# A change to a kernel

A Trainium2 kernel in raw Bass. Each change is traced through the code before it is run; then its result is given, and at the end why.

## The inputs

The reference program's inputs, by name, type and shape:

~~~text
L0_attn_hidden_states: float32 [32, 256, 128]
L0_attn_Wq: float32 [128, 128]
L0_attn_bq: float32 [128]
L0_attn_Wk: float32 [128, 128]
L0_attn_bk: float32 [128]
L0_attn_Wv: float32 [128, 128]
L0_attn_bv: float32 [128]
L0_attn_rel_bias: float32 [32, 16]
L0_ffn_w_up: float32 [512, 128]
L0_ffn_w_down: float32 [128, 512]
L1_attn_w_attn: float32 [128, 384]
L1_attn_b_attn: float32 [384]
L1_attn_w_proj: float32 [128, 128]
L1_attn_b_proj: float32 [128]
L1_ffn_Wr: float32 [128, 8]
L1_ffn_W1: float32 [8, 128, 512]
L1_ffn_b1: float32 [8, 512]
L1_ffn_W2: float32 [8, 512, 128]
L1_ffn_b2: float32 [8, 128]
L2_attn_W_in: float32 [512, 128]
L2_attn_conv_w: float32 [256, 1, 4]
L2_attn_conv_b: float32 [256]
L2_attn_W_x: float32 [96, 256]
L2_attn_W_dt: float32 [256, 64]
L2_attn_b_dt: float32 [256]
L2_attn_log_A: float32 [256, 16]
L2_attn_D_param: float32 [256]
L2_attn_W_out: float32 [128, 256]
L2_attn_ln_w: float32 [128]
L2_attn_ln_b: float32 [128]
L2_ffn_router_weight: float32 [32, 128]
L2_ffn_e_score_bias: float32 [32]
L2_ffn_gate_up_proj: float32 [32, 128, 128]
L2_ffn_down_proj: float32 [32, 128, 64]
L2_ffn_shared_gate_w: float32 [128, 128]
L2_ffn_shared_up_w: float32 [128, 128]
L2_ffn_shared_down_w: float32 [128, 128]
L3_attn_Wz: float32 [128, 128]
L3_attn_bz: float32 [128]
L3_attn_Wh: float32 [128, 128]
L3_attn_bh: float32 [128]
L3_attn_swish_beta: float32 []
L3_attn_ln_gamma: float32 [128]
L3_attn_ln_beta: float32 [128]
L3_ffn_U1: float32 [128, 32]
L3_ffn_V1: float32 [32, 512]
L3_ffn_b1: float32 [512]
L3_ffn_U2: float32 [512, 32]
L3_ffn_V2: float32 [32, 128]
L3_ffn_b2: float32 [128]
~~~

## The kernel

This version passes the check below. Parts that the changes do not touch are left out, as marked.

~~~python
import math
from contextlib import ExitStack
import numpy as np
import concourse.bass as bass
from concourse import mybir
F32 = mybir.dt.float32
BF16 = mybir.dt.bfloat16
HOST_BF16 = mybir.dt.np(BF16)
ALU = mybir.AluOpType
ACT = mybir.ActivationFunctionType
AX = mybir.AxisListType
P = 128
B, S, D = 32, 256, 128
TILES = B * S // P
TB = S // P
H, DH = 16, 8
EPS = 1e-5
def wait(eng, sem, value):
    if not isinstance(value, int) or value > 0:
        eng.wait_ge(sem, value)
def waits(eng, *pairs):
    pairs = [(sem, v if isinstance(v, int) else eng.snap(v)) for sem, v in pairs]
    for sem, v in pairs:
        wait(eng, sem, v)
# ... lines 25 to 28 left out
    def sb(self, name, shape, dt=F32):
        return self.ctx.enter_context(self.nc.sbuf_tensor(f"{self.name}_{name}", shape, dt))
# ... lines 31 to 39 left out
def norm_factors(nc, res, name, then=None):
    st, mean, rstd, rstd2 = res["stats"], res["mean"], res["rstd"], res["rstd2"]
    with ExitStack() as ctx:
        sc = Scope(nc, ctx, name)
# ... lines 44 to 85 left out
def straight(eng, step, n, lead, back=0):
# ... lines 87 to 91 left out
ATT_BUF, ATT_PARTS = 4, 3
def attention_buffers(nc, ctx, a):
    sc = Scope(nc, ctx, "att")
    held = {"Qp": [sc.sb(f"Qp{i}", [P, H, S], BF16) for i in range(ATT_BUF)],
            "Kp": [sc.sb(f"Kp{i}", [P, H, S], BF16) for i in range(ATT_BUF)],
            "V": [sc.sb(f"V{i}", [P, TB, H, 32]) for i in range(ATT_BUF)],
            "wu": sc.sb("wu", [P, 4, P]), "wd": sc.sb("wd", [P, 4, P])}
    shapes = {"wqkv": [P, 3, P], "bqk": [P, 2], "bv": [P, P], "wproj": [P, P], "bproj": [1, P]}
    held["second"] = {n: sc.sb(n, shape) for n, shape in shapes.items()}
    held["second"].update({n: sc.sb(n, [P, P], BF16) for n in ("maskq", "maskk")})
    held["sources"] = {"wqkv": a["L1_qkv"], "bqk": a["L1_bqk"], "bv": a["L1_bv"], "wproj": a["L1_attn_w_proj"],
                       "bproj": a["L1_bproj"], "maskq": a["c_maskq"], "maskk": a["c_maskk"]}
    held["second_loaded"] = sc.sem("second_loaded")
    return held
# ... lines 106 to 112 stand in the diff
    K0Q, K1Q = S, (P if causal else S)
    with ExitStack() as ctx:
        sc = Scope(nc, ctx, name)
        bqs = sc.sb("bqs", [P, 1])
        if causal:
            wqkv, bqk, bv, wproj, bproj, maskq, maskk = (
                held["second"][n] for n in "wqkv bqk bv wproj bproj maskq maskk".split())
        else:
            wqkv, bqk, bv = sc.sb("wqkv", [P, 3, P]), sc.sb("bqk", [P, 2]), sc.sb("bv", [P, P])
        xn = [sc.sb(f"xn{i}", [P, TB, D]) for i in range(2)]
        xnT = sc.sb("xnT", [P, S])
        qk32 = sc.sb("qk32", [P, 2 * S])
# ... lines 125 to 130 stand in the diff
        probs = sc.sb("Pr", [P, NP, 2 * S])
        Pr = [probs[:, i] for i in range(NP)]
        FROM = S - BAND
        osb = [sc.sb(f"osb{i}", [P, S]) for i in range(2)]
        rc = [sc.sb(f"rc{i}", [P, TB, 4]) for i in range(2)]
        prod = [sc.sb(f"prod{i}", [P, TB, 4, DH]) for i in range(2)]
        Sx = [sc.ps(f"Sx{i}", [P, 2 * S]) for i in range(2)]
        SA = [sc.ps(f"SA{i}", [P, 2 * S]) for i in range(2)]
        SB = sc.ps("SB", [P, 2 * S])
# ... lines 140 to 143 left out
        if causal:
# ... lines 145 to 147 left out
            bpart = [sc.sb(f"bpart{i}", [1, P], BF16) for i in range(NPART)]
            bparts, onesb = sc.sb("bparts", [NPART, P], BF16), sc.sb("onesb", [NPART, P], BF16)
        else:
            bmax = sc.sb("bmax", [P, H, BAND], BF16)
            bexp = sc.sb("bexp", [P, NPART, H, BAND], BF16)
            flip = sc.sb("flip", [P, P], BF16)
            band = sc.sb("band", [P, H, BAND])
            tmp, dif, var, nvar = (sc.sb(n, [P, TILES]) for n in ("tmp", "dif", "var", "nvar"))
# ... lines 156 to 162 stand in the diff
        LATE = 4
        BANDS = [range(h, min(h + 3, H)) for h in range(0, H, 3)]
        def slot(b, j):
            return (b + 2, j - LATE) if j >= LATE else (b + 1, j + 8 - LATE)
        SLOTS = 2 * NPART + 2
        packing = [nc.dram_tensor(f"{name}_packing{i}", [SLOTS, DH, H, S], BF16, kind="Internal").ap()
                   for i in range(2)]
        ROWS3 = NPART * DH
        ident, identb = res["ident"], res["identb"]
# ... lines 172 to 174 left out
        else:
# ... lines 176 to 179 left out
            bias = BiasSetup(nc, sc, w, bmax, bexp, BAND, [Sx[0], Sx[1], SA[0]], probs)
        def pair(bank, wd):
            return bank[:, 0:2 * wd].rearrange("p (u q) -> p u q", u=2)
        with nc.Block() as block:
            @block.sync
            def _(sp):
                def part_of_x(i):
                    t = slice(i * FIRST, (i + 1) * FIRST)
                    sp.dma_start(x[:, t], x_rows[:, t]).then_inc(x_in[i], 16)
                def constants(k, sem):
                    sp.wait_ge(s["k_cleared"], k + 1)
                    sp.dma_start(Kp[k][MROW:MROW + 2], w["krows"][0:2]).then_inc(sem, 16)
                    sp.dma_start(Kp[k][CROW:CROW + 6], w["krows"][2:8]).then_inc(sem, 16)
# ... lines 193 to 198 stand in the diff
                else:
# ... lines 200 to 205 stand in the diff
                        sp.dma_start(dst[:], w[n]).then_inc(s["tern_loaded"], 16)
                def step(b, k, a, x_, m, c, p):
                    if a:
                        kb = (k + 3) % BUF
                        dram = packing[kb % 2]
                        if not causal and b <= 0:
                            sp.wait_ge(s["cleared"], kb + 1)
                            sp.wait_ge(s["k_cleared"], kb + 1)
                        if causal and b == -1:
                            sp.wait_ge(s["bsplit"], 5)
                            for i in range(NPART):
                                sp.dma_start(bparts[i:i + 1], bpart[i][:]).then_inc(s["bplaced"], 16)
                        wait(sp, s["split_done"], b + 4)
                        sp.dma_start(dram[0:2 * NPART].rearrange("n e h q -> (e h) n q"),
                                     parts[:].rearrange("p c i q -> p (c i) q")).then_inc(s["written"], 16)
                        sp.dma_start(dram[2 * NPART:SLOTS].rearrange("n e h q -> (e h) n q"),
                                     parts[:, 1, 0:2, :]).then_inc(s["written"], 16)
# ... lines 223 to 228 stand in the diff
                                .then_inc(s["packed"], 16)
                            sp.dma_start(Kp[kb][r], dram[NPART + j:2 * NPART + j].rearrange("n e h q -> (n e) h q"))\
# ... lines 231 to 236 stand in the diff
                        constants(2, s["late_consts"])
                        constants(3, s["late_consts"])
                    if not causal and b == 4:
                        for n, t in held["second"].items():
                            sp.dma_start(t[:], held["sources"][n]).then_inc(held["second_loaded"], 16)
                run_steps(sp, step)
            @block.gpsimd
            def _(g):
                def clear():
                    for k in range(BUF):
# ... lines 247 to 251 left out
                        nc.gpsimd.memset(V[k][:, :, :, DH:DH + 1], 1.0).then_inc(s["ones"], 1)
# ... lines 253 to 273 left out
                def step(b, k, a, x_, m, c, p):
# ... lines 275 to 278 left out
                    bb = b + 3
                    wait(g, s["written"], 32 * bb)
                    wait(g, s["first_part"], bb + 1)
                    q2, r2 = (t[:].rearrange("p (c q) -> p c q", c=2) for t in (qk32, rest))
                    for out in (r2, parts[:, :, 1, :]):
# ... lines 284 to 289 stand in the diff
                run_steps(g, step)
            @block.scalar
            def _(act):
                if not causal:
                    bias.load(act)
                    act.dma_start(ident[:], res["ident_in"]).then_inc(s["idents"], 16)
                    act.dma_start(identb[:], res["identb_in"]).then_inc(s["idents"], 16)
# ... lines 297 to 313 left out
                def project(bb):
                    wait(act, s["xn_used"], bb + 1)
                    wait(act, s["v_mm"], bb)
                    nc.scalar.activation(xnT[:], TURN[:, 0:S], ACT.Copy).then_inc(s["xt_ready"], 1)
                def split(bb):
                    wait(act, s["qk_mm"], bb + 1)
                    wait(act, s["split_done"], bb)
                    wait(act, s["written"], 32 * bb)
# ... lines 322 to 325 left out
                    wait(act, s["qk_ev"], 2 * bb + 2)
                    nc.scalar.activation(parts[:, :, 0, :], qk32[:].rearrange("p (c q) -> p c q", c=2), ACT.Copy)\
                        .then_inc(s["first_part"], 1)
                def evac(b, c):
                    wait(act, s["pv_done"], 16 * b + 4 * c + 4)
                    wait(act, s["ot_mm"], 4 * b + c - 1)
                    nc.scalar.activation(osb[c % 2][:], O[c % 2][:, 0:S], ACT.Copy).then_inc(s["o_ev"], 1)
                def step(b, k, a, x_, m, c, p):
                    for j in range(8):
                        if c:
                            at = 2 * j % NP
                            wait(act, s["pv_done"], 16 * b + 2 * j + 2 - NP)
                            wait(act, s["sa_mm"] if causal else s["biased"], 8 * b + j + 1)
                            nc.scalar.activation(probs[:, at:at + 2, 0:K0Q], pair(SA[j % 2], K0Q), ACT.Exp)\
                                .then_inc(s["ea_done"], 1)
                            wait(act, s["sb_mm"], 8 * b + j + 1)
                            nc.scalar.activation(probs[:, at:at + 2, K0Q:K0Q + K1Q], pair(SB, K1Q), ACT.Exp)\
                                .then_inc(s["eb_done"], 1)
                        if m and j == LATE + 1:
                            kb = (k + 1) % BUF
                            wait(act, s["mt_mm"], b + 2)
                            wait(act, s["mpacked"], 16 * (b + 1))
                            nc.scalar.activation(mrow[kb % 2][:], mps[0:2 * H, :], ACT.Copy).then_inc(s["mrow_ready"], 1)
                            wait(act, s["mrow_ready"], b + 2)
                            act.dma_start(Qp[kb][MROW:MROW + 2, :, :], mrow[kb % 2][:, :]).then_inc(s["mpacked"], 16)
# ... lines 351 to 370 left out
            def _(v):
# ... lines 372 to 401 left out
                def split_bproj():
# ... lines 403 to 405 left out
                    nc.vector.tensor_tensor(brest[:], bproj[:], bpart[0][:], ALU.subtract).then_inc(s["bsplit"], 1)
                    v.wait_ge(s["bsplit"], 3)
# ... lines 408 to 413 stand in the diff
                if not causal:
                    nc.vector.memset(res["ones"][:], 1.0)
# ... lines 416 to 419 left out
                def finish(b, k, c):
# ... lines 421 to 424 left out
                    nc.vector.reciprocal(rc[q][:], o4[:, :, :, DH]).then_inc(s["cseq"], 1)
                    wait(v, s["cseq"], n + 1)
                    for t in range(TB):
                        dst = y[k % 2][:, t, 32 * c:32 * c + 32].rearrange("p (h e) -> p h e", h=4) if causal \
# ... lines 429 to 437 left out
                def add_band(b, j):
                    v.wait_ge(s["sa_mm"], 8 * b + j + 1)
                    near = pair(SA[j % 2], K0Q)[:, :, 0:BAND]
                    nc.vector.tensor_tensor(near, near, band[:, 2 * j:2 * j + 2], ALU.add).then_inc(s["biased"], 1)
                def split_maxima(bb, kb):
                    wait(v, s["red_done"], 16 * bb + 16)
                    wait(v, s["mt_mm"], bb - 1)
                    mp = mparts[kb]
                    nc.vector.tensor_scalar(mp[:, :, 0], Mx[kb][:], -1.0, None, ALU.mult).then_inc(s["mseq"], 1)
                    wait(v, s["mseq"], bb + 1)
                    nc.vector.scalar_tensor_tensor(out=mp[:, :, 1], in0=Mx[kb][:], scalar=-1.0, in1=mp[:, :, 0],
                                                   op0=ALU.mult, op1=ALU.subtract).then_inc(s["mp_ready"], 1)
                def step(b, k, a, x_, m, c, p):
                    if a:
                        bb = b + 3
                        wait(v, s["xn_used"], bb - 1)
# ... lines 454 to 458 left out
                    if not causal and b == -3:
                        bias.split(v)
                        v.wait_ge(s["ones"], BUF)
# ... lines 462 to 470 left out
                    for j in range(8):
                        bb, jj = slot(b, j)
                        if not causal and b == -1 and j == LATE:
                            for g, hs in enumerate(BANDS):
                                v.wait_ge(s["band_mm"], g + 1)
                                nc.vector.tensor_copy(band[:, hs[0]:hs[-1] + 1].rearrange("p h q -> p (h q)"),
                                                      SA[g % 2][:, 0:len(hs) * BAND]).then_inc(s["band_ev"], 1)
                            v.wait_ge(s["band_ev"], len(BANDS))
                        if c and not causal:
                            if j == 0:
                                add_band(b, 0)
# ... lines 482 to 493 stand in the diff
                        if c and j % 2 == 1 and j > 1:
                            finish(b, k, (j - 3) // 2)
                        if p and j == 1:
                            finish(b - 1, k + 3, 3)
                            if not causal:
                                wait(v, s["fin"], 4 * b)
                                for t in range(TB):
                                    nc.vector.bn_stats(stats[:, TB * (b - 1) + t, :], x[:, TB * (b - 1) + t, :])
                        if a and j == 5:
                            bb = b + 3
                            wait(v, s["v_mm"], bb + 1)
                            wait(v, s["pv_done"], 16 * (bb - 3))
                            for t in range(TB):
                                nc.vector.tensor_tensor(
                                    V[(k + 3) % BUF][:, t, :, 0:DH],
                                    TURN[:, t * P:t * P + P].rearrange("p (h e) -> p h e", h=H),
                                    bv[:].rearrange("p (h e) -> p h e", h=H), ALU.add).then_inc(s["v_ready"], 1)
                        if causal and p and j == 7:
                            wait(v, s["pr_mm"], b)
                            xs = x[:, bass.ds(TB * (b - 1), TB), :]
                            nc.vector.tensor_tensor(xs, xs, TURN[:, 0:S].rearrange("p (t d) -> p t d", t=TB), ALU.add)\
                                .then_inc(s["pr_done"], 1)
                            wait(v, s["pr_done"], b + 1)
                            for t in range(TB):
                                nc.vector.bn_stats(stats[:, TB * (b - 1) + t, :], x[:, TB * (b - 1) + t, :])
                run_steps(v, step)
            @block.tensor
            def _(pe):
                if not causal:
# ... lines 523 to 545 stand in the diff
                    Q, K, h0 = Qp[k], Kp[k], 2 * j
                    both = pair(SA[j % 2], K0Q)
                    wait(pe, s["ea_done"], 8 * b + j - 1)
                    for u in range(2):
                        last = nc.tensor.matmul(both[:, u], K[:, h0 + u, 0:P], Q[:, h0 + u, :],
                                                start=(u == 0), stop=(u == 1 and not causal))
                    if causal:
                        last = nc.tensor.matmul(both[:, :, 0:P], identb[:],
                                                maskk[:].unsqueeze(1).to_broadcast([P, 2, P]), start=False, stop=True)
                    last.then_inc(s["sa_mm"], 1)
                def scores_far(b, k, j):
                    Q, K, h0 = Qp[k], Kp[k], 2 * j
                    both = pair(SB, K1Q)
                    wait(pe, s["eb_done"], 8 * b + j)
# ... lines 560 to 569 left out
                    last.then_inc(s["sb_mm"], 1)
                def values(b, k, c):
                    wait(pe, s["o_ev"], 4 * b + c - 1)
                    wait(pe, s["cseq"], 3 * (4 * b + c - 1))
                    wait(pe, s["ea_done"], 8 * b + 2 * c + 2)
                    wait(pe, s["eb_done"], 8 * b + 2 * c + 2)
# ... lines 576 to 579 left out
                    for i in range(4):
                        h, r = 4 * c + i, 32 * i
                        nc.tensor.matmul(O[c % 2][r:r + 32, S - K1Q:S], V[k][:, 1, h, :],
                                         Pr[h % NP][:, K0Q:K0Q + K1Q], start=False, stop=True)\
                            .then_inc(s["pv_done"], 1)
# ... lines 585 to 589 left out
                uses = {"T": (3, "xt_ready", 1), "K": (3, "qk_ev", 2), "Y": (-1, "yt_ev", 1),
                        "M": (1, "mrow_ready", 1), "V": (3, "v_ready", 2), "R": (-1, "pr_done", 1)}
                order = [u for u in uses if causal or u not in "YR"]
                def claim(use, b):
                    at = order.index(use)
                    for n, u in enumerate(order):
                        off, sem, times = uses[u]
                        done = b + off + (1 if n < at else 0)
# ... lines 598 to 606 stand in the diff
                        if c:
                            if j == 0:
                                scores_near(b, k, 0)
# ... lines 610 to 612 left out
                        if m and j == LATE + 1:
                            wait(pe, s["mp_ready"], b + 2)
# ... lines 615 to 619 left out
                            last.then_inc(s["mt_mm"], 1)
# ... lines 621 to 626 left out
                        if causal and p and j == 7:
                            wait(pe, s["yt_ev"], b)
                            wait(pe, s["bplaced"], NPART * 16)
                            claim("R", b)
                            for t in range(TB):
                                nc.tensor.matmul(TURN[:, t * P:t * P + P], yT[:, t * P:t * P + P], wproj[:],
                                                 start=True, stop=False)
                                last = nc.tensor.matmul(TURN[:, t * P:t * P + P], onesb[:], bparts[:],
# ... lines 635 to 642 stand in the diff
                        if not causal and b == -2 and j == 0:
                            pe.wait_ge(s["abs_done"], 2)
                            nc.tensor.matmul(SA[1][:, 0:2], res["ones"][:], total[:], start=True, stop=True)\
                                .then_inc(s["shares_mm"], 1)
                        if not causal and b == -1 and j == LATE:
                            pe.wait_ge(s["thr_ready"], 2)
                            pe.wait_ge(bias.band_placed, NPART * 16)
                            for g, hs in enumerate(BANDS):
                                wait(pe, s["band_ev"], g - 1)
                                for i in range(NPART):
                                    last = nc.tensor.matmul(
                                        SA[g % 2][:, 0:len(hs) * BAND].rearrange("p (h q) -> p h q", q=BAND),
                                        flip[:], bexp[:, i, hs[0]:hs[-1] + 1, :],
# ... lines 656 to 664 stand in the diff
                                last = nc.tensor.matmul(TURN[:, t * P:t * P + P], xnT[:, t * P:t * P + P],
                                                        wqkv[:, 2, :], start=True, stop=True)
                            last.then_inc(s["v_mm"], 1)
                        if c and j % 2 == 0 and j:
                            values(b, k, j // 2 - 1)
                        if p and j == 0:
                            values(b - 1, (k + 3) % BUF, 3)
                        if a and j == 0:
                            wait(pe, s["xn_ready"], 2 * bb + 2)
# ... lines 674 to 677 left out
                        if a and j == 1:
                            wait(pe, s["xt_ready"], bb + 1)
# ... lines 680 to 689 left out
def run_steps(eng, step):
    for b in range(-3, B + 1):
        step(b, b % 4, b + 3 < B, 0 <= b + 2 < B, 0 <= b + 1 < B, 0 <= b < B, b >= 1)
class BiasSetup:
    def __init__(self, nc, sc, w, bmax, bexp, BAND, banks, scratch):
        self.nc, self.w, self.bmax, self.bexp, self.BAND = nc, w, bmax, bexp, BAND
        self.NPART, self.N = NPART, N = 3, 512
        self.rel = sc.sb("rel", [32, H])
# ... lines 698 to 704 stand in the diff
        (self.loaded, self.made, self.got, self.seq, self.stored, self.placed, self.band_placed, self.crows_stored) = (
            sc.sem("bias_" + n) for n in "loaded made got seq stored placed band_placed crows_stored".split())
        self.LP = [bank[0:H, :] for bank in banks]
    def load(self, eng):
        eng.dma_start(self.rel[:], self.w["rel"]).then_inc(self.loaded, 16)
        eng.dma_start(self.hot, self.w["hot"]).then_inc(self.loaded, 16)
    def store(self, sp):
        NPART, N, lparts = self.NPART, self.N, self.lparts
        sp.wait_ge(self.seq, 5)
        sp.dma_start(self.lines.rearrange("i h n -> h i n"), lparts[:]).then_inc(self.stored, 16)
        for i in range(NPART):
            sp.dma_start(self.crows_by_part[:, i].rearrange("c h q -> h c q"),
                         lparts[:, i, 2 * N:3 * N].rearrange("h (c q) -> h c q", c=2)).then_inc(self.crows_stored, 16)
    def place(self, eng):
        N = self.N
# ... lines 720 to 725 stand in the diff
    def look_up(self, pe):
        pe.wait_ge(self.loaded, 32)
        for i in range(3):
            self.nc.tensor.matmul(self.LP[i], self.rel[:], self.hot[:, i, :], start=True, stop=True)\
                .then_inc(self.made, 1)
    def copy_lines(self, act):
        N, line = self.N, self.line
# ... lines 733 to 735 left out
    def split(self, v):
        N, line, lrest, lparts, seq = self.N, self.line, self.lrest, self.lparts, self.seq
        vector = self.nc.vector
        v.wait_ge(self.got, 3)
        vector.tensor_copy(lparts[:, 0], line[:]).then_inc(seq, 1)
        v.wait_ge(seq, 1)
        vector.tensor_tensor(lrest[:], line[:], lparts[:, 0], ALU.subtract).then_inc(seq, 1)
        v.wait_ge(seq, 2)
        vector.tensor_copy(lparts[:, 1], lrest[:]).then_inc(seq, 1)
        v.wait_ge(seq, 3)
        vector.tensor_tensor(line[:], lrest[:], lparts[:, 1], ALU.subtract).then_inc(seq, 1)
        v.wait_ge(seq, 4)
        vector.tensor_copy(lparts[:, 2], line[:]).then_inc(seq, 1)
# ... lines 749 to 751 left out
def attention_constants():
    bf = HOST_BF16
    n = 512
    hot = np.zeros((32, 3, n), np.float32)
    for c in range(2 * S - 1):
        hot[bucket(c - (S - 1)), 0, c] += 1.0
        hot[bucket((S - 1) - c), 1, c] += 1.0
    hot[31, 0:2, 0:2 * S - 1] -= 1.0
    hot[31, 2, 0:S] = 1.0
    hot[0, 2, S:S + P] = 1.0
    hot[31, 2, S + P:2 * S] = 1.0
    krows = np.zeros((8, H, S), bf)
# ... lines 764 to 772 stand in the diff
    for t in range(G):
        nc.vector.tensor_scalar(out[:, t], res["x"][:, G * g + t], res["mean"][:, bass.ds(G * g + t, 1)],
                                rstd[:, bass.ds(G * g + t, 1)], ALU.subtract, ALU.mult).then_inc(inc, 1)
# ... lines 776 to 778 left out
def ternary_ffn(nc, res, name):
# ... lines 780 to 782 left out
    with ExitStack() as ctx:
        sc = Scope(nc, ctx, name)
        wu, wd = res["held"]["wu"], res["held"]["wd"]
# ... lines 786 to 792 left out
        T = sc.ps("T", [P, GT])
# ... lines 794 to 842 left out
        def _(act):
            def step(g, k, on):
                if on(2):
                    wait(act, xn_used, g + 3)
                    wait(act, up_mm, C * (g + 1))
                    nc.scalar.activation(xnT[k][:], T[:], ACT.Copy).then_inc(xt_ready, 1)
# ... lines 849 to 888 left out
    sc = res["scope"]
    tiles = {n: sc.sb(f"{name}_{n}", *(shape if isinstance(shape, tuple) else (shape,))) for n, shape in shapes.items()}
    loaded = sc.sem(f"{name}_loaded")
    def load(sp, only=None):
# ... lines 893 to 895 left out
    res[name] = (tiles, loaded, 16 * len(tiles))
# ... lines 897 to 912 left out
def lowrank_ffn(nc, res, name, out):
    x, ident = res["x"], res["ident"]
    C, R = 4, 32
    held, loaded, LOADS = res["low"]
    u1, v1, u2, v2, b1, b2 = (held[n] for n in ("u1", "v1", "u2", "v2", "b1", "b2"))
    norm_factors(nc, res, name + "n")
    with ExitStack() as ctx:
        sc = Scope(nc, ctx, name)
# ... lines 921 to 924 left out
        T, PP, QQ = (sc.ps(n, [P, GT]) for n in ("T", "PP", "QQ"))
# ... lines 926 to 931 left out
        def _(sp):
            rows = out.rearrange("b (t p) d -> p (b t) d", p=P)
            for g in range(GROUPS):
                sp.wait_ge(added, g + 1)
                sp.dma_start(rows[:, G * g:G * g + G], x[:, G * g:G * g + G]).then_inc(stored, 16)
# ... lines 937 to 965 left out
        def _(act):
            act.wait_ge(loaded, LOADS)
            def step(g, k, on):
                if on(2):
                    wait(act, xn_used, g + 3)
                    wait(act, p_mm, g + 2)
                    nc.scalar.activation(xnT[:], T[:], ACT.Copy).then_inc(xt_ready, 1)
                if on(1):
                    wait(act, up_mm, g + 2)
                    wait(act, q_mm, g)
                    for c in range(C):
                        nc.scalar.activation(hT[(k + 1) % 2][:, c], U[c][:], ACT.Gelu_apprx_tanh,
                                             bias=b1[:, c:c + 1]).then_inc(gelu, 1)
# ... lines 979 to 1013 left out
def expert_choice(nc, res, name, w, load_next):
    x, ident = res["x"], res["ident"]
    E, C = 8, 4
    N = TILES * P
    K = 2 * N // E
    ROW = D + E
    A = K // P
# ... lines 1021 to 1027 left out
    with ExitStack() as outer:
# ... lines 1029 to 1032 left out
        iota, slot = so.sb("iota", [TILES, K]), so.sb("slot", [P, A])
        crow, span = so.sb("crow", [TILES, E, P + 3], BF16), so.sb("span", [TILES, E, 2])
        big, copied = so.sem("big"), so.sem("copied")
        same, prior, tcol = so.sb("same", [P, P]), so.sb("prior", [P, P]), so.sb("tcol", [TILES, 1])
        small = so.sem("small")
        def loads(sp):
            for dst, src in ((same, "same"), (prior, "before"), (tcol, "tcol")):
                sp.dma_start(dst[:], w[src]).then_inc(small, 16)
        def late_loads(sp):
            sp.dma_start(sum_v, x[:]).then_inc(copied, 16)
            for dst, src in ((w1, "w1"), (w2, "w2"), (b1, "b1"), (b2, "b2"), (iota, "iota"), (slot, "slot")):
                sp.dma_start(dst[:], w[src]).then_inc(big, 16)
        router_scores(nc, res, so, name, w, wts, E, loads, late_loads, rows_v)
        choose(nc, res, name, wts, E, K, crow, span, rows_v, (same, prior, tcol, small))
        with ExitStack() as ctx:
# ... lines 1048 to 1054 left out
            hot = [sc.sb(f"hot{i}", [TILES, GT], BF16) for i in range(2)]
            skip, cnt, at = sc.sb("skip", [P, G]), sc.sb("cnt", [P, G]), sc.sb("at", [P, G])
# ... lines 1057 to 1061 left out
            T = sc.ps("T", [P, GT])
# ... lines 1063 to 1070 left out
            res["back"] = [(lo, hi, res["scope"].sem(f"back{lo}")) for lo, hi in ((0, G), (G, 16), (16, 32), (32, 48), (48, TILES))]
# ... lines 1072 to 1074 left out
            def _(sp):
# ... lines 1076 to 1081 left out
                for lo, hi, back in res["back"]:
                    sp.dma_start(x[:, lo:hi], sum_v[:, lo:hi]).then_inc(back, 16)
# ... lines 1084 to 1169 left out
            def _(act):
# ... lines 1171 to 1174 left out
                def gelus(n):
                    e = n // QUARTERS
                    wait(act, down_mm, n - 1)
                    for c in range(C):
                        act.wait_ge(up_mm, n * C + c + 1)
                        nc.scalar.activation(hT[n % 2][:, c], U[c % 2][:], ACT.Gelu,
                                             bias=b1[:, e, c:c + 1]).then_inc(gelu, 1)
# ... lines 1182 to 1187 left out
            def _(pe):
# ... lines 1189 to 1203 left out
                def up(n):
# ... lines 1205 to 1210 left out
                def down(n):
# ... lines 1212 to 1240 left out
def router_scores(nc, res, so, name, w, wts, E, loads, late_loads, keep):
    x, ident = res["x"], res["ident"]
    with ExitStack() as ctx:
        sc = Scope(nc, ctx, name + "r")
# ... lines 1245 to 1250 left out
        T = [sc.ps(f"T{i}", [P, GT]) for i in range(2)]
# ... lines 1252 to 1320 left out
        sc = Scope(nc, ctx, name + "c")
        same, before, tcol, loaded = held
# ... lines 1323 to 1331 left out
        tiles = TILES // BL
# ... lines 1333 to 1419 left out
def choose_constants():
    r = np.arange(P)
    same = (r[:, None] % 8 == r[None, :] % 8)
    before = same & (r[:, None] < r[None, :])
    k = np.arange(2 * TILES * P // 8, dtype=np.float32)
    return {"iota": np.tile(k, (TILES, 1)), "slot": k.reshape(-1, P).T, "tcol": k[:TILES].reshape(TILES, 1),
            "same": same.astype(np.float32), "before": before.astype(np.float32)}
def routed_and_recurrence(nc, res, name, load_next):
    x, ident = res["x"], res["ident"]
    E, PAIRS, TOP = 32, 16, 6
    NQ = PAIRS + 1
    norm_factors(nc, res, name + "n")
    with ExitStack() as ctx:
        sc = Scope(nc, ctx, name)
        held, loaded, LOADS = res["routed"]
        wr, bias, fresh, wg, wu, wd = (held[n] for n in "wr bias fresh wg wu wd".split())
# ... lines 1436 to 1455 left out
        X = sc.ps("X", [P, GT])
# ... lines 1457 to 1459 left out
        crows = nc.dram_tensor(name + "_crows", [2, E, GT], F32, kind="Internal").ap()
# ... lines 1461 to 1615 left out
                    nc.vector.tensor_tensor(sg[k][:], sg[k][:], UB[k][:], ALU.mult).then_inc(s["mseq"], 1)
# ... lines 1617 to 1709 left out
        def _(pe):
# ... lines 1711 to 1730 left out
            def up(g, j, q):
# ... lines 1732 to 1788 left out
def state_space(nc, res, name, load_next):
    x, ident = res["x"], res["ident"]
    NB, N, CH = GT // S, 16, 2
    with ExitStack() as ctx:
        sc = Scope(nc, ctx, name)
        held, loaded, LOADS = res["state"]
        win, wk, wdl, wbc, wdt, wout = (held[n] for n in "win cw wdl wbc wdt wout".split())
        cbias, bdt, dpar, lnw, lnb, la, sel = (held[n] for n in "cbias bdt dpar lnw lnb la sel".split())
        A = sc.sb("A", [P, CH, N])
# ... lines 1798 to 1807 left out
        dtl, bf, br = sc.sb("dtl", [P, GT]), sc.sb("bf", [P, GT]), sc.sb("br", [P, GT])
# ... lines 1809 to 1916 left out
        def _(act):
# ... lines 1918 to 1922 left out
            def first():
# ... lines 1924 to 1931 left out
                nc.scalar.activation(xnp[:, :, 3:PADW], M[:].rearrange("p (b s) -> p b s", b=NB), ACT.Identity,
                                     bias=lnb[:], scale=lnw[:]).then_inc(s["m_read"], 1)
# ... lines 1934 to 1961 left out
            def front(g, k, n):
                b, j = g + 1, (k + 1) % 2
                if n == 0:
# ... lines 1965 to 1967 left out
                    for t in range(G):
                        at = b * G + t
                        nc.scalar.activation(xn[:, t], x[:, at], ACT.Identity, bias=shift[:, at:at + 1],
                                             scale=res["rstd2"][:, at:at + 1]).then_inc(s["xn_ready"], 1)
                if n == 1:
                    wait(act, s["f_mm"], U * b + 1)
                    nc.scalar.activation(xnp[:, :, 3:PADW], M[:].rearrange("p (b s) -> p b s", b=NB), ACT.Identity,
                                         bias=lnb[:], scale=lnw[:]).then_inc(s["m_read"], 1)
                if n in (3, 5):
# ... lines 1977 to 1979 left out
                    nc.scalar.activation(u[j][:, c], M[:], ACT.Identity, bias=cbias[:, c:c + 1]).then_inc(s["m_read"], 1)
# ... lines 1981 to 1992 left out
                if n in (9, 10):
# ... lines 1994 to 1996 left out
                    nc.scalar.activation(et[:, c], M[:], ACT.Exp, bias=bdt[:, c:c + 1]).then_inc(s["m_read"], 1)
                if n == 12:
                    wait(act, s["capped"], b + 1)
                    nc.scalar.activation(et[:], et[:], ACT.Ln, bias=1.0).then_inc(s["ln_done"], 1)
                    wait(act, s["ln_done"], b + 1)
                    wait(act, s["scanned"], N * (b - 1))
                    nc.scalar.activation(dtA[j][:], et[:], ACT.Identity, bias=least[:]).then_inc(s["dt_done"], 1)
# ... lines 2004 to 2014 left out
            def grow_rows(g):
                for t in range(G):
                    at = g * G + t
                    nc.scalar.activation(x[:, at], x[:, at], ACT.Identity, bias=lower[:, at:at + 1],
                                         scale=grow[:, at:at + 1]).then_inc(s["grown"], 1)
# ... lines 2020 to 2044 left out
        def _(v):
# ... lines 2046 to 2095 left out
            def first():
# ... lines 2097 to 2146 left out
        def _(pe):
            pe.wait_ge(loaded, LOADS)
            def first():
# ... lines 2150 to 2253 left out
def program(nc, a, out):
    with ExitStack() as ctx:
        sc = Scope(nc, ctx, "g")
        res = {"x": sc.sb("x", [P, TILES, D]), "stats": sc.sb("stats", [P, TILES, 6]),
               "mean": sc.sb("mean", [P, TILES]), "rstd": sc.sb("rstd", [P, TILES]), "rstd2": sc.sb("rstd2", [P, TILES]),
               "ident": sc.sb("ident", [P, P]), "identb": sc.sb("identb", [P, P], BF16),
               "ones": sc.sb("ones", [P, P]),
               "ident_in": a["c_ident"], "identb_in": a["c_identb"], "out": out}
        res["scope"] = sc
        with ExitStack() as first:
            res["held"] = attention_buffers(nc, first, a)
            for stage in (l0_attn, l0_ffn, l1_attn):
                stage(nc, res, a)
        for stage in (l1_ffn, l2_attn, l2_ffn_l3_attn, l3_ffn):
            stage(nc, res, a)
# ... lines 2269 to 2275 stand in the diff
def l0_ffn(nc, res, a):
    ternary_ffn(nc, res, "f1")
def l3_ffn(nc, res, a):
# ... lines 2279 to 2302 left out
def layout(i):
    def dh(w):
        return w.reshape(w.shape[0], H, DH).transpose(0, 2, 1).reshape(w.shape[0], D)
    def rows(v, n=P):
# ... lines 2307 to 2357 left out
    down = i["L2_ffn_down_proj"].reshape(16, 2, D, 64).transpose(1, 3, 0, 2).reshape(P, 16, D)
# ... lines 2359 to 2375 left out
~~~

## The check

Each version is built for the chip and then run in the instruction-level simulator with its race detector on. The run must end, and the outputs must be finite and agree with the reference within bounds. A version can fail by a data race, a semaphore race, a deadlock, NaN or inf, wrong values, a read of memory that it has not written, or a refusal by the build. The simulator fills memory that was never written with NaN and refuses most reads of bytes that still belong to an earlier tile.

## Change 1, to the kernel above

~~~diff
--- before.py
+++ after.py
@@ -106,7 +106,7 @@
 def attention(nc, res, name, w, causal, held):
     x, mean, rstd, stats = res["x"], res["mean"], res["rstd"], res["stats"]
     scale = 1.0 / math.sqrt(DH)
-    CROW, MROW, KM = 3 * 3 * DH, 96, 96
+    CROW, MROW = 3 * 3 * DH, 96
     NPART, BUF, NP = ATT_PARTS, ATT_BUF, 8
     BAND = 160
     FIRST = 8
@@ -125,6 +125,7 @@
         rest = sc.sb("rest", [P, 2 * S])
         parts = sc.sb("parts", [P, 2, NPART, S], BF16)
         Qp, Kp, V = held["Qp"], held["Kp"], held["V"]
+        Qm, Km = ([sc.sb(f"{n}{i}", [P, 4, S], BF16) for i in range(2)] for n in ("Qm", "Km"))
         Mx = [sc.sb(f"Mx{i}", [P, TB, H]) for i in range(2)]
         mparts = [sc.sb(f"mparts{i}", [P, TB, P // H, H], BF16) for i in range(2)]
         mrow = [sc.sb(f"mrow{i}", [2 * H, S], BF16) for i in range(2)]
@@ -156,7 +157,7 @@
             share, total, thr = sc.sb("share", [P, 512]), sc.sb("total", [P, 2]), sc.sb("thr", [P, 2, 2])
             above, below = sc.sb("above", [P, 2, 512]), sc.sb("below", [P, 2, 512])
         SEMS = ("w v_zero cleared k_cleared ones consts late_consts xn_ready xn_used xt_ready qk_mm qk_ev first_part v_mm v_ready seq split_done written packed "
-                "mx_mm red_done mseq mp_ready mt_mm mrow_ready mpacked sa_mm sb_mm ea_done eb_done pv_done "
+                "m_cleared m_consts m_rows mpk mx_mm red_done mseq mp_ready mt_mm mrow_ready mpacked sa_mm sb_mm ea_done eb_done pv_done "
                 "o_ev ot_mm cseq fin rseq yt_mm yt_ev pr_mm pr_done band_mm band_ev biased bsplit bplaced "
                 "idents norm_step var_ready root_ready tern_loaded abs_done shares_mm thr_ready tern").split()
         s = {n: sc.sem(n) for n in SEMS}
@@ -193,6 +194,10 @@
                     sp.wait_ge(s["cleared"], k + 1)
                     sp.wait_ge(bias.crows_stored, NPART * 16)
                     sp.dma_start(Qp[k][CROW:CROW + 6], bias.crows).then_inc(sem, 16)
+                def rows_of_maxima(k):
+                    sp.wait_ge(bias.crows_stored, NPART * 16)
+                    for r in range(4):
+                        sp.dma_start(Qm[k][32 * r + 24:32 * r + 30], bias.crows[:, 4 * r:4 * r + 4]).then_inc(s["m_rows"], 16)
                 if causal:
                     for k in range(BUF):
                         sp.dma_start(Qp[k][CROW:CROW + 6], w["zrows"]).then_inc(s["consts"], 16)
@@ -200,6 +205,8 @@
                     part_of_x(0)
                     for dst, src in loads:
                         sp.dma_start(dst, src).then_inc(s["w"], 16)
+                    for k in range(2):
+                        sp.dma_start(Km[k][:], w["kmrows"]).then_inc(s["m_consts"], 16)
                     for i in range(1, TILES // FIRST):
                         part_of_x(i)
                     for dst, n in zip(weights, ("up", "down")):
@@ -223,6 +230,19 @@
                         wait(sp, s["written"], 32 * (b + 4))
                         if m:
                             wait(sp, s["mpacked"], 16 * (b + 2))
+                        if b == -3:
+                            sp.wait_ge(s["m_cleared"], 4 if causal else 2)
+                            if not causal:
+                                sp.wait_ge(s["m_consts"], 32)
+                        wait(sp, s["mx_mm"], 16 * (b + 2))
+                        mb = (b + 3) % 2
+                        for r in range(4):
+                            hs = slice(4 * r, 4 * r + 4)
+                            for dst, at, lo, hi in ((Qm, 0, 0, 2), (Qm, 16, 0, 1), (Km, 0, NPART, NPART + 1),
+                                                    (Km, 8, NPART, NPART + 2)):
+                                to = 32 * r + at
+                                sp.dma_start(dst[mb][to:to + DH * (hi - lo)],
+                                             dram[lo:hi, :, hs].rearrange("n e h q -> (n e) h q")).then_inc(s["mpk"], 16)
                         for j in range(3):
                             r = slice(j * ROWS3, (j + 1) * ROWS3)
                             sp.dma_start(Qp[kb][r], dram[0:NPART].rearrange("n e h q -> (n e) h q"))\
@@ -231,6 +251,8 @@
                                 .then_inc(s["packed"], 16)
                     if not causal and b == -3:
                         bias.store(sp)
+                        rows_of_maxima(0)
+                        rows_of_maxima(1)
                         constants(0, s["consts"])
                         constants(1, s["consts"])
                     if not causal and b == -2:
@@ -284,6 +306,7 @@
                         nc.gpsimd.tensor_tensor(out, q2, parts[:, :, 0, :], ALU.subtract).then_inc(s["seq"], 1)
                     wait(g, s["seq"], 2 * bb + 2)
                     wait(g, s["packed"], 6 * 16 * bb)
+                    wait(g, s["mpk"], 16 * 16 * bb)
                     wait(g, s["pv_done"], 16 * b)
                     nc.gpsimd.tensor_tensor(parts[:, :, 2, :], r2, parts[:, :, 1, :], ALU.subtract)\
                         .then_inc(s["split_done"], 1)
@@ -408,6 +431,8 @@
                     nc.vector.tensor_copy(bpart[1][:], brest[:]).then_inc(s["bsplit"], 1)
                     v.wait_ge(s["bsplit"], 4)
                     nc.vector.tensor_tensor(bpart[2][:], brest[:], bpart[1][:], ALU.subtract).then_inc(s["bsplit"], 1)
+                for tile in (*Qm, *Km) if causal else Qm:
+                    nc.vector.memset(tile[:].rearrange("p h q -> p (h q)").bitcast(F32), 0.0).then_inc(s["m_cleared"], 1)
                 for i in range(2):
                     nc.vector.memset(mparts[i][:], 0.0)
                 nc.vector.memset(Mx[0][:, 0, 0:1], 0.0).then_inc(s["pr_done"], 1)
@@ -482,12 +507,13 @@
                             if j < 7:
                                 add_band(b, j + 1)
                         if (x_ if j >= LATE else m):
-                            for t in range(TB):
-                                wait(v, s["mx_mm"], 16 * bb + (2 * jj + t + 1))
-                                wd = P * (t + 1) if causal else S
+                            i, t = divmod(jj, 2)
+                            wd = P * (t + 1) if causal else S
+                            for e in range(2):
+                                wait(v, s["mx_mm"], 16 * bb + (2 * jj + e + 1))
                                 nc.vector.tensor_reduce(
-                                    Mx[(k + 2 - (j < LATE)) % 2][:, t, 2 * jj:2 * jj + 2],
-                                    Sx[t][:, 0:2 * wd].rearrange("p (h q) -> p h q", h=2), AX.X, ALU.max
+                                    Mx[(k + 2 - (j < LATE)) % 2][:, t, 4 * e + i::8],
+                                    Sx[e][:, 0:2 * wd].rearrange("p (h q) -> p h q", h=2), AX.X, ALU.max
                                 ).then_inc(s["red_done"], 1)
                         if m and j == LATE - 1:
                             split_maxima(b + 1, (k + 1) % 2)
@@ -523,23 +549,23 @@
                     bias.look_up(pe)
                     pe.wait_ge(s["idents"], 32)
                 pe.wait_ge(w_in, W_ALL)
-                def maxima(b, kb, j):
-                    for t in range(TB):
-                        n = 16 * b + 2 * j + t
-                        wait(pe, s["red_done"], n - 1)
-                        wd = P * (t + 1) if causal else S
-                        both = Sx[t][:, 0:2 * wd].rearrange("p (u q) -> p u q", u=2)
-                        for u in range(2):
-                            h = 2 * j + u
-                            nc.tensor.matmul(both[:, u], Qp[kb][0:KM, h, t * P:t * P + P], Kp[kb][0:KM, h, 0:wd],
-                                             start=(u == 0), stop=False)
+                def maxima(b, j):
+                    i, t = divmod(j, 2)
+                    wd = P * (t + 1) if causal else S
+                    wait(pe, s["red_done"], 16 * b + 2 * j)
+                    both = [Sx[e][:, 0:2 * wd].rearrange("p (u q) -> p u q", u=2) for e in range(2)]
+                    for r in range(4):
+                        rows = slice(32 * r, 32 * r + 32)
+                        nc.tensor.matmul(both[r % 2][:, r // 2], Qm[b % 2][rows, i, t * P:t * P + P],
+                                         Km[b % 2][rows, i, 0:wd], start=(r < 2), stop=False)
+                    for e in range(2):
                         if causal:
-                            last = nc.tensor.matmul(both[:, :, wd - P:wd], identb[:],
+                            last = nc.tensor.matmul(both[e][:, :, wd - P:wd], identb[:],
                                                     maskq[:].unsqueeze(1).to_broadcast([P, 2, P]), start=False, stop=True)
                         else:
                             lo, hi = (0, P) if t == 0 else (FROM, S)
-                            last = nc.tensor.matmul(both[:, :, lo:hi], flip[:],
-                                                    bmax[:, 2 * j:2 * j + 2, P * (1 - t) + lo - FROM:P * (1 - t) + hi - FROM],
+                            last = nc.tensor.matmul(both[e][:, :, lo:hi], flip[:],
+                                                    bmax[:, 4 * e + i::8, P * (1 - t) + lo - FROM:P * (1 - t) + hi - FROM],
                                                     start=False, stop=True)
                         last.then_inc(s["mx_mm"], 1)
                 def scores_near(b, k, j):
@@ -598,9 +624,12 @@
                         wait(pe, s[sem], times * max(0, min(done, B)) + (1 if u == "R" else 0))
                 def step(b, k, a, x_, m, c, p):
                     bb = b + 3
+                    if b == 0:
+                        pe.wait_ge(s["consts"], (BUF if causal else 6) * 16)
                     if not causal and b == 0:
                         pe.wait_ge(s["band_ev"], len(BANDS))
                     if c:
+                        wait(pe, s["packed"], 6 * 16 * (b + 1))
                         wait(pe, s["mpacked"], 16 * (b + 1))
                         wait(pe, s["v_ready"], 2 * (b + 1))
                     for j in range(8):
@@ -635,8 +664,10 @@
                                                         start=False, stop=True)
                             last.then_inc(s["pr_mm"], 1)
                         if b == -2 and j == LATE:
-                            pe.wait_ge(s["consts"], (BUF if causal else 6) * 16)
-                            if not causal:
+                            if causal:
+                                pe.wait_ge(s["m_cleared"], 4)
+                            else:
+                                pe.wait_ge(s["m_rows"], 8 * 16)
                                 pe.wait_ge(bias.placed, 16)
                         if not causal and b == 0 and j == LATE:
                             pe.wait_ge(s["late_consts"], 6 * 16)
@@ -656,9 +687,9 @@
                                         start=(i == 0), stop=(i == NPART - 1))
                                 last.then_inc(s["band_mm"], 1)
                         if x_ and j == LATE:
-                            wait(pe, s["packed"], 6 * 16 * (b + 3))
+                            wait(pe, s["mpk"], 16 * 16 * (b + 3))
                         if (x_ if j >= LATE else m):
-                            maxima(slot(b, j)[0], (k + 2 - (j < LATE)) % BUF, slot(b, j)[1])
+                            maxima(*slot(b, j))
                         if a and j == 5:
                             claim("V", b)
                             for t in range(TB):
@@ -698,7 +729,7 @@
         self.hot = scratch[0:32, 3:6]
         self.line = scratch[0:H, 0:3].rearrange("p i n -> p (i n)")
         self.lrest = scratch[0:H, 3:6].rearrange("p i n -> p (i n)")
-        self.lparts = sc.sb("lparts", [H, NPART, 3 * N], BF16)
+        self.lparts = bexp[0:H].rearrange("p i h q -> p (i h q)")[:, 0:NPART * 3 * N].rearrange("p (i n) -> p i n", i=NPART)
         self.lines = nc.dram_tensor(sc.name + "_lines", [NPART, H, 3 * N], BF16, kind="Internal").ap()
         crows = nc.dram_tensor(sc.name + "_crows", [2, NPART, H, S], BF16, kind="Internal").ap()
         self.crows_by_part, self.crows = crows, crows.rearrange("c i h q -> (c i) h q")
@@ -720,6 +751,7 @@
         eng.wait_ge(self.stored, 16)
         eng.dma_start(self.bmax[:], bass.AP(self.lines.tensor, N + S - self.BAND,
                                             [[1, P], [3 * N, H], [1, self.BAND]])).then_inc(self.placed, 16)
+        eng.wait_ge(self.crows_stored, self.NPART * 16)
         for i in range(self.NPART):
             eng.dma_start(self.bexp[:, i], bass.AP(self.lines.tensor, i * H * 3 * N + S - P,
                                                    [[1, P], [3 * N, H], [1, self.BAND]])).then_inc(self.band_placed, 16)
@@ -764,9 +796,12 @@
     krows[0:2] = 1.0
     krows[2:5, :, 0:P] = 1.0
     krows[5:8, :, P:] = 1.0
+    kmrows = np.zeros((4, 32, 4, S), bf)
+    kmrows[:, 24:27, :, 0:P] = 1.0
+    kmrows[:, 27:30, :, P:] = 1.0
     keep = np.tril(np.ones((P, P), bool))
     maskq = np.where(keep, 0.0, -1e30).astype(bf)
-    return {"hot": hot, "krows": krows, "zrows": np.zeros((6, H, S), bf), "maskq": maskq, "maskk": np.ascontiguousarray(maskq.T),
+    return {"hot": hot, "krows": krows, "kmrows": kmrows.reshape(P, 4, S), "zrows": np.zeros((6, H, S), bf), "maskq": maskq, "maskk": np.ascontiguousarray(maskq.T),
             "ident": np.eye(P, dtype=np.float32), "identb": np.eye(P, dtype=bf),
             "flip": np.ascontiguousarray(np.eye(P, dtype=bf)[::-1])}
 def normed(nc, v, res, out, g, rstd, inc):
@@ -2269,7 +2304,7 @@
 def l0_attn(nc, res, a):
     attention(nc, res, "a0", {"x": a["x"], "wqkv": a["L0_qkv"], "bqk": a["L0_bqk"], "bv": a["L0_bv"],
                               "rel": a["L0_attn_rel_bias"], "hot": a["c_hot"], "flip": a["c_flip"],
-                              "krows": a["c_krows"], "up": a["L0_up"], "down": a["L0_down"]}, False, res["held"])
+                              "krows": a["c_krows"], "kmrows": a["c_kmrows"], "up": a["L0_up"], "down": a["L0_down"]}, False, res["held"])
 def l1_attn(nc, res, a):
     norm_factors(nc, res, "n2")
     attention(nc, res, "a2", {"zrows": a["c_zrows"]}, True, res["held"])
~~~

### Trace

1. Diff in order.
 - `KM` dropped.
 - New bf16 `Qm`, `Km`, two each of [P,4,S].
 - Semaphores `m_cleared m_consts m_rows mpk` added.
 - `rows_of_maxima` puts `bias.crows` in `Qm` rows 32r+24..32r+29; `Km` is loaded from `kmrows`.
 - SP issues 16 packing DMAs per batch on `mpk`.
 - GpSimd waits on `mpk`.
 - Vector memsets `Qm` (`Km` too when causal).
 - Vector reductions and `maxima` are re-indexed: four 32-row matmuls into banks `Sx[0]`, `Sx[1]`.
 - PE waits for `consts` and `packed` move to `b == 0` and `if c`.
 - `lparts` becomes a view of `bexp`, with a wait on `crows_stored` in `place`.
 - `kmrows` constant and argument added.

2. Space and names. Each new tile takes 4·256·2 = 2048 bytes per partition, 8 KiB together. Non-causal, `lparts` gives back 3·1536·2 = 9216 bytes, so that stage shrinks by 1 KiB. Causal grows by 8 KiB but lacks `bexp` (15360 bytes), `band` (10240) and `bmax` (5120). No total can be formed. The view needs 4608 elements of the 3·16·160 = 7680 in a `bexp` row, so it fits. Forwarding the constants dictionary to `a["c_kmrows"]` is a left-out line.

3. Do the rows pair correctly? DRAM slots are 0..2 = Q parts, 3..5 = K parts, 6..7 = K parts 0,1. `Qm` rows 0–15 take Q0,Q1 and rows 16–23 take Q0. `Km` rows 0–7 take K0, rows 8–23 take K0,K1. Products: Q0K0, Q1K0, Q0K1. Rows 24–26 and 27–29 pair `crows` with ones on columns 0..127 and 128..255, as `krows` does. Dropping smaller products only shifts the softmax maximum slightly, and the same rounded maximum enters every score of a row. The values hold.

4. Head indices. Group r holds heads 4r..4r+3. `both[r % 2][:, r // 2]` with r = e+2u gives head 4e+i+8u; `Mx[..., 4 * e + i::8]` and `bmax[:, 4 * e + i::8, ...]` select 4e+i and 4e+i+8. For j=0: i=0, t=0, heads 0,8 in `Sx[0]` and 4,12 in `Sx[1]`. For j=3: i=1, t=1, heads 1,9 and 5,13. For j=7: i=3, t=1, heads 3,11 and 7,15. All 16 heads at both t are covered.

5. Is every byte of `Qm`/`Km` written before the first read? Vector memsets both `Qm` before its loop. SP at b=-3 waits `m_cleared` 2 (4 when causal) and, non-causal, `m_consts` 32 before any packing DMA. `rows_of_maxima` comes later in SP's program, so it also follows the memset. PE at b=-2 waits `m_rows` 128 = 2 buffers·4·16, and `mpk` 256 = 16·16. Rows 30–31 come from the memset or the `kmrows` zeros. The m_rows and packing destinations are disjoint. Closed.

6. Reuse of a `Qm` slot. SP step b fills slot (b+3)%2, last used by batch b+1, after `wait(sp, s["mx_mm"], 16 * (b + 2))`. At b=-1 that is 16, batch 0 complete, while slot 0 gets batch 2. At b=28, the last packing, it is 480: batches 0..29. The completion increment sits on the final identity or flip matmul, and the Trainium skill (TensorE page) states that matmuls complete in program order, so earlier row-tile reads are done. Could it hang? Batch b+1 ends at PE step b, j=3, which needs `mpk` 256·(b+2), from SP step b-1. No cycle.

7. DRAM `packing` reuse: two buffers. GpSimd waits `mpk` 256·bb before `split_done` for batch bb; SP writes DRAM only after that. Batch bb-1's reads are then finished too, and batches never mix on `mpk`, so a full count has one meaning. The same gate keeps `packed` apart.

8. Moved waits. `Qp`/`Kp` are now read only by scores (and the left-out lines). At b=0 PE waits `consts` (96 non-causal = 2·3·16; 64 causal) and `packed` 96. `late_consts` at b=0, LATE precedes batch 2's scores. Did the old `consts` wait at b=-2 also protect the `Sx` banks, which `BiasSetup` uses as `LP`? Its replacement `m_rows` follows `crows_stored`, which follows `seq` 5, which follows `got` 3. Assuming `got` counts the line copies in left-out code, the ordering survives. Refilling `Qp[kb]` still rests on `mpacked` 16·(b+2), whose chain passes PE step b after step b-1's scores.

9. The `bexp` alias. Vector writes the view in `split`; SP's `stored` DMA and three `crows_stored` DMAs read it. `place` waits `stored` 16 and the new `crows_stored` 48 before overwriting `bexp`. All four readers are covered. `store` issues the crows DMAs straight after the lines DMA without further waits, so no new cycle appears.

10. Reduction order. PE waits `red_done` 16b+2j before writing both banks; Vector waits `mx_mm` 16bb+2jj+e+1. First trip: 0, then 1 and 2. Batch 1, j=4: PE waits 24. Last, batch 31, j=7: 510, then 511 and 512. `split_maxima` still waits 16bb+16. Vector's part of iteration j-1 needs only PE's part of j-1, so taking both banks at once does not hang.

11. PSUM bits. r=0 starts `Sx[0]`, r=1 starts `Sx[1]`; r=2,3 do not start and write the other half's columns, where bits are clear, so they overwrite. The mask or bias matmul then adds. Each output spans at most 512 fp32. K=32 operands start at partitions 0/32/64/96, which the skill allows, both operands alike.

12. Row tiles sharing a bank: r=0 and r=2 both write `Sx[0]`, r=1 and r=3 `Sx[1]`, with no semaphore between them. The PSUM page of the Trainium skill says different row tiles may not access one bank at the same time and reports a collision on the chip. Only one matmul of another bank stands between each pair, and the tensor page reports such tiles starting about 4 ns apart. On silicon this is a real exposure. Whether the check's simulator, which issues PE work in program order on one queue, reports it cannot be told from the printed lines; writes on one engine to disjoint columns are not a byte race.

13. Weighing. Counts, rows, heads, reuse and aliasing close. The riskiest new access is step 12's pair of row tiles in one bank; nothing printed closes it except PE program order. The riskiest reuse, `Qm` by the packing DMAs, is closed by `wait(sp, s["mx_mm"], 16 * (b + 2))`. The forecast is a pass, with a bank conflict as the main alternative.

Verdict before the run: it passes the check (chance of passing: 73 in 100).

### Result

The version failed with a data race.

~~~text
PsumBankConflict: PSUM bank conflict (core 0): PE WRITE(a0_Sx0) and the earlier PE WRITE(a0_Sx0) both use PSUM bank 0, partitions 0-31, and nothing orders them: the earlier instruction is PE instruction #15 and engine PE is only synchronized with PE instructions through #14. PSUM collision: two Tensor Engine matmuls from different row tiles (stationary operands at SBUF partitions 0 and 64, tiling mode 32x128) write the same PSUM bank quadrant (partitions 0-127 and 0-127) without ordering. The PE array runs different row tiles of one tiling mode concurrently; on trn2 this is NRT error 1004 (PSUM_COLLISION) at 4 or more fp32 columns per matmul and silently wrong sums at 1-2 columns.
Prior Instruction I-6584 :  PE Matmult wait:S[a0_mpk]>=256 out=[dt.float32@a0_Sx0_set:[[512, 128], [1, 256]]] in=[dt.bfloat16@a0_Km0_set:[[1024, 32], [1, 256]], dt.bfloat16@a0_Qm0_set:[[1024, 32], [1, 128]]] start_tensor_calc=True stop_tensor_calc=False tile_size=(32, 128) tile_position=(0, 0) 
Current Instruction I-6586 :  PE Matmult out=[dt.float32@a0_Sx0_set+256:[[512, 128], [1, 256]]] in=[dt.bfloat16@a0_Km0_set+65536:[[1024, 32], [1, 256]], dt.bfloat16@a0_Qm0_set+65536:[[1024, 32], [1, 128]]] start_tensor_calc=False stop_tensor_calc=False tile_size=(32, 128) tile_position=(64, 0) 
~~~

## Trying a fix

Step 12 found this fault. The pair reported on `a0_Sx0`, I-6584 at `tile_position=(0, 0)` and I-6586 at `(64, 0)`, is r=0 and r=2; r=1 and r=3 repeat it in `Sx[1]`. Each bank needs one row tile per call, since no printed bank is spare.

~~~diff
--- before.py
+++ after.py
@@ -509,9 +509,10 @@
                         if (x_ if j >= LATE else m):
                             i, t = divmod(jj, 2)
+                            h0 = 8 * (i // 2) + 2 * (i % 2)
                             wd = P * (t + 1) if causal else S
                             for e in range(2):
                                 wait(v, s["mx_mm"], 16 * bb + (2 * jj + e + 1))
                                 nc.vector.tensor_reduce(
-                                    Mx[(k + 2 - (j < LATE)) % 2][:, t, 4 * e + i::8],
+                                    Mx[(k + 2 - (j < LATE)) % 2][:, t, h0 + 4 * e:h0 + 4 * e + 2],
                                     Sx[e][:, 0:2 * wd].rearrange("p (h q) -> p h q", h=2), AX.X, ALU.max
                                 ).then_inc(s["red_done"], 1)
@@ -552,11 +553,14 @@
                 def maxima(b, j):
                     i, t = divmod(j, 2)
+                    h0 = 8 * (i // 2) + 2 * (i % 2)
                     wd = P * (t + 1) if causal else S
                     wait(pe, s["red_done"], 16 * b + 2 * j)
                     both = [Sx[e][:, 0:2 * wd].rearrange("p (u q) -> p u q", u=2) for e in range(2)]
-                    for r in range(4):
-                        rows = slice(32 * r, 32 * r + 32)
-                        nc.tensor.matmul(both[r % 2][:, r // 2], Qm[b % 2][rows, i, t * P:t * P + P],
-                                         Km[b % 2][rows, i, 0:wd], start=(r < 2), stop=False)
+                    for u in range(2):
+                        for e in range(2):
+                            r, at = divmod(h0 + 4 * e + u, 4)
+                            rows = slice(32 * r, 32 * r + 32)
+                            nc.tensor.matmul(both[e][:, u], Qm[b % 2][rows, at, t * P:t * P + P],
+                                             Km[b % 2][rows, at, 0:wd], start=(u == 0), stop=False)
                     for e in range(2):
                         if causal:
@@ -566,5 +570,5 @@
                             lo, hi = (0, P) if t == 0 else (FROM, S)
                             last = nc.tensor.matmul(both[e][:, :, lo:hi], flip[:],
-                                                    bmax[:, 4 * e + i::8, P * (1 - t) + lo - FROM:P * (1 - t) + hi - FROM],
+                                                    bmax[:, h0 + 4 * e:h0 + 4 * e + 2, P * (1 - t) + lo - FROM:P * (1 - t) + hi - FROM],
                                                     start=False, stop=True)
                         last.then_inc(s["mx_mm"], 1)
~~~

Each call now writes bank e from one row tile: 0 and 1 for i below 2, then 2 and 3. Calls are separated by `mx_mm` and `red_done`, whose counts stay. `h0` is 0, 2, 8, 10, so h0+4e+u names all 16 heads once at each t, and PE, `bmax` and `Mx` agree. No tile or semaphore is added. The remaining risk is a later fault hidden by this early stop, in the packing, the causal stage or the values. Chance of passing: 84 in 100.

The patched version passed the check.

The run confirms that with one row tile per bank in each call the check passes; the patched version was not run on a chip. The patch cures the fault. It gives up the overlap of four row tiles: a call now uses two. "Each bank needs one row tile per call" is too strong: a semaphore wait between r=0 and r=2, and between r=1 and r=3, would also order the writes.

## Why change 1 failed

The rule that decides the case is in the PSUM page of the Trainium skill: different row tiles of one tiling mode can run concurrently and may not write one bank quadrant at the same time, even at disjoint columns. Before the change both matmuls of a bank took `Qp[kb][0:KM, ...]`, which starts at partition 0, so they shared a row tile. A chip would be harmed: the page measures error 1004 at 4 or more fp32 columns. This kernel on a chip: not run.

The trace in hindsight. Step 12 went wrong. It listed the pairs and quoted the rule, then put them aside with "writes on one engine to disjoint columns are not a byte race". That assumed the checker looks only at bytes, while the check's data race includes a PSUM bank conflict.

Step 13 then counted "PE program order" as protection, though matmuls that start and complete in order still overlap. Step 11 settled accumulation bits and legal start partitions without asking about overlap.

The printed code decided it: start partition 32r, bank `r % 2`, no wait inside the loop. The counts in steps 2, 5 and 10 hold on recounting. Step 6 is off by one where it says "from SP step b-1": SP step b' brings `mpk` to 256·(b'+4), so 256·(b+2) is reached by SP step b-2, and its finding of no cycle stands. The patched version showed no second fault.

To carry over. When matmuls of one tiling mode use different row tiles, list the start partition and PSUM bank of each. Two different row tiles of one tiling mode in one bank quadrant need an ordering beyond PE program order, even at disjoint columns.
